# A change to a kernel

A Trainium2 kernel in raw Bass. Each change is traced through the code before it is run; then its result is given, and at the end why.

## The inputs

The reference program's inputs, by name, type and shape:

~~~text
x: float32 [4, 1024, 256]
ctx_1024: float32 [4, 77, 256]
mask_BxS_ff1: float32 [4, 1024]
mask_BxS2_ik0: int32 [4, 77]
L0_xattn_Ws: float32 [256, 256]
L0_xattn_W: float32 [256, 256]
L0_xattn_w: float32 [256, 1]
L0_xattn_b: float32 [1, 256]
L0_xattn_Wcw: float32 [1, 256]
L0_xattn_bcw: float32 [1]
L0_xattn_Wcb: float32 [1, 256]
L0_xattn_bcb: float32 [1]
L0_ffn_gate: float32 [256, 8]
L0_ffn_W1: float32 [8, 256, 1024]
L0_ffn_b1: float32 [8, 1024]
L0_ffn_W2: float32 [8, 1024, 256]
L0_ffn_b2: float32 [8, 256]
L0_ffn_Ws1: float32 [256, 1024]
L0_ffn_bs1: float32 [1024]
L0_ffn_Ws2: float32 [1024, 256]
L0_ffn_bs2: float32 [256]
~~~

## The kernel

This version passes the check below. Parts that the changes do not touch are left out, as marked.

~~~python
from contextlib import ExitStack
import concourse.bass as bass
from concourse import mybir
F32 = mybir.dt.float32
F32R = mybir.dt.float32r
BF16 = mybir.dt.bfloat16
I32 = mybir.dt.int32
U32 = mybir.dt.uint32
ALU = mybir.AluOpType
ACT = mybir.ActivationFunctionType
AX = mybir.AxisListType
P = 128
BANK = 512
EPS = 1e-5
NEG = 1e30
PAD = -3.0e38
CAP_FACTOR = 1.0
MIN_CAP = 8
RSQRT_MAGIC = 1597463007.0
FIRST_BIT = 29
BASE, TOP = 16512, 229344
EARLY_PAIR, LATE_SPLIT = 8, 8
FIRST_DIRECT = (4, 3, 3, 3, 2, 2, 2, 2)
AHEAD = 3
LAG = 2
LIST_FILL = (2, 3)
SPLIT_TERMS = ((1, 0), (0, 1), (0, 0))
ROUTE_PLACES = FIRST_BIT + 1 + 4
def tanh_blocks(B, UPB, C, T, G):
    rows = -(-T // G)
    blocks = []
    def block(units, k):
        pieces = [(r, G * k + r, c) for r in range(G) if G * k + r < T for c in range(C)]
        if len(units) == 1 or len(pieces) <= G:
            blocks.append((units, k, pieces))
        else:
            for c in range(C):
                blocks.append((units, k, [p for p in pieces if p[2] == c]))
    for bb in range(B):
        pair = tuple(range(bb * UPB, (bb + 1) * UPB))
        early = EARLY_PAIR if bb == 0 else 0
        late = LATE_SPLIT if bb == B - 1 else rows
        for k in range(early):
            block(pair[:1], k)
        for k in range(early, late):
            block(pair, k)
        for unit in pair[1:]:
            for k in range(early):
                block((unit,), k)
        for unit in pair:
            for k in range(late, rows):
                block((unit,), k)
    return blocks
def direct_pieces(n, units, pieces):
    if n < len(FIRST_DIRECT):
        return FIRST_DIRECT[n]
    if len(units) > 1:
        return 1 if n % 3 == 0 and len(pieces) > 2 else 0
    return 1
def work_order(blocks, B, UPB, C, M, J, E, XB, NH):
    UNITS = B * UPB
    LAST = len(blocks)
    va, vb = UNITS - 2, UNITS - 1
    passes = len(SPLIT_TERMS) * C
    order, slots = [], {}
    starts = [min(n for n in range(LAST) if UPB * bb in blocks[n][0]) for bb in range(B)]
    ends_at = {v: max(n for n in range(LAST) if v in blocks[n][0]) for v in range(UNITS)}
    def at_slots(base, places, stages):
        for place, steps in zip(places, stages, strict=True):
            slots.setdefault(base + place, []).extend(steps)
    def pre(v):
        return [[("x_stats", v)], [("x_guess", v), ("x_newton", v)], [("x_norm", v)], [("x_turn", v, c) for c in range(C)],
                [("x_turned", v, c) for c in range(C)], *[[("project", v, co)] for co in range(C)],
                *[[("feat", v, co)] for co in range(C)]]
    def tail(v):
        return [[("rho_out", v)], [("rho_turn", v)], [("att_shift", v)], [("att_exp", v)], [("weigh", v, 0)],
                [("weigh", v, 1), ("gate_in", v)], [("gates", v)], [("y_guess", v), ("y_newton", v)],
                [("y_norm", v), ("store_xn2", v)], [("y_turn", v, c) for c in range(C)],
                *[[("y_turned", v, c)] for c in range(C)], [("whole", v)], [("logits", v)],
                [("logits_out", v), ("logits_turn", v)], [("logits_shift", v)]]
    def probs_of(v):
        return [[("logits_exp", v)], [("router", v)]]
    def down_ends(v):
        steps = [("down_end", v, half) for half in range(2)]
        steps.append(("store_out", v))
        if v + XB < UNITS:
            steps.append(("load_x", v + XB))
        return steps
    first = pre(0)
    for steps in first[:2]:
# ... lines 91 to 95 left out
    for steps in first[2:5]:
        order.extend(steps)
    order += [("txt_bias", co) for co in range(C)]
    for steps in first[5:]:
# ... lines 100 to 106 left out
        before = starts[bb - 1]
# ... lines 108 to 119 left out
        begin, step = (starts[bb] + 15, 2.0) if bb + 1 < B else (starts[bb] + 14, 1.6)
# ... lines 121 to 126 left out
    def add(n):
        order.append(("add", n))
# ... lines 129 to 139 left out
    filler = [slots[n] for n in sorted(slots)]
    def fill(n=1):
        for _ in range(n):
            if filler:
                order.extend(filler.pop(0))
    def late_ffn(v):
        steps = []
        for m in range(M + 1):
            if m < M:
                steps.append([("up", v, m, 0, passes), ("gelu", v, m)])
            if m > 0:
                steps += [[("down", v, m - 1, 0, J // 2)], [("down", v, m - 1, J // 2, J)]]
        steps.append(down_ends(v))
        return steps
    filler += late_ffn(va) + late_ffn(vb)
    def split(ex):
        return [step for name in ("w1", "w2") for step in (("split_hi", name, ex), ("split_lo", name, ex))]
    end = tail(vb)
    end[7] = [("y_guess", vb), ("y_newton_last", vb)]
    order += [*end[0], *end[1], *end[2], ("att_exp", vb), ("logits_exp", va), *end[4], *end[5], *end[6], ("router", va), *end[7]]
    fill(5)
    for steps in (end[8], end[9]):
        order += steps
    fill(1)
    order += [*end[10], *end[11], *end[13]]
    fill(2)
    order += [("exp_again",), *end[12], *end[14], *end[15], ("logits_exp", vb)]
    fill(1)
    order += [("router", vb)]
    order += [("values",), ("load_expert", 0), *split(0), ("load_expert", 1)]
    for hf in range(NH):
        order += [("probs_turn", hf), ("probs_out", hf)]
    for bit in range(FIRST_BIT, -1, -1):
        order += [("count", bit), ("total", bit)]
        fill()
        order.append(("decide", bit))
    order += [("above",), ("total_above",)]
    fill()
    order.append(("left",))
    for name in ("equal", "chosen"):
        order += [("ranks", name), ("rank_total", name)]
        fill()
        order.append(("ranked", name))
    order.append(("slots_turn",))
    fill()
    order.append(("slots",))
    for ex in range(2):
        order.append(("mark", ex))
        fill(LIST_FILL[ex])
        for q in range(4):
            order += [("mark_slots", ex, q), ("list", ex, q)]
        order += [("listed", ex), ("fold", ex), ("folded", ex), ("gather", ex)]
    order.append(("load_b2",))
    def turn_gathered(ex):
        return [step for c in range(C) for step in (("g_turn", ex, c), ("g_hi", ex, c), ("g_lo", ex, c))]
    def up(ex, m):
        return [("e_up", ex, m), ("e_gelu", ex, m), ("e_hi", ex, m), ("e_lo", ex, m)]
# ... lines 197 to 201 left out
    for ex in range(E):
# ... lines 203 to 223 left out
def xattn_moe_kernel(nc, x, ctx_rows, ctx_mask, Ws, W, w, b, Wcw, bcw, Wcb, bcb,
                     gate, W1, b1, W2, b2, Ws1, bs1, Ws2, bs2, out, xn2_dram):
    B, S, D = x.shape
    T = ctx_rows.shape[1]
    E, _, H = W1.shape
    C = D // P
    M = H // P
    TOK = BANK
    J = TOK // P
    UPB = S // TOK
    UNITS = B * UPB
    NTOK = B * S
    NT = NTOK // P
    CAP = max(MIN_CAP, int(CAP_FACTOR * NTOK / E))
    A = CAP // P
    G = 4
    I = -(-T // G)
    R = G * I
    ZB, XB, UR = 4, 6, 4
    WIDTH = UPB * TOK
    JT = P // E
    NH = NT // JT
    HC = 4
    NL = 3
    assert D % P == 0 and CAP == TOK and I <= 32 and NT % JT == 0 and NH == 2 and UNITS % 2 == 0 and P % E == 0
    with ExitStack() as ctx:
        cursor = [BASE]
        def sb(name, shape, dt=F32, at=None):
            n = 1
            for k in shape[1:]:
                n *= k
            where = cursor[0] if at is None else at
            if at is None:
                cursor[0] += -(-n * (2 if dt == BF16 else 4) // 32) * 32
            return nc.alloc_sbuf_tensor_at(name, shape, dt, offset=where)
# ... lines 259 to 266 left out
        ident = sb("ident", [P, P])
        ones = sb("ones", [P, P])
        same_expert = sb("same_expert", [P, P])
        earlier_tile = sb("earlier_tile", [P, P])
# ... lines 271 to 277 left out
        NV = M * E + M + 4 * C
# ... lines 279 to 289 left out
        sm = sb("sm", [P, 2, 8, J])
        wb = sb("wb", [P, 2, 2, J])
        lg = sb("lg", [P, UNITS, J, E])
        lg_t = sb("lg_t", [P, 2, P])
        spare = sb("spare", [P, 2])
        probs = sb("probs", [P, NT, E])
        pt = sb("pt", [P, NH * P])
        eq = sb("eq", [P, NH * P])
        gt = sb("gt", [P, NH * P])
        scan = sb("scan", [P, NH * P])
        cur = sb("cur", [P, 4], I32)
        okbit = sb("okbit", [P, 2], I32)
        cnt = sb("cnt", [P, 8])
        off = sb("off", [P, NH])
        picked = sb("picked", [P, P])
        idx = sb("idx", [P, NL, A], I32)
        score = sb("score", [P, NL, A])
        first = cursor[0]
        z = sb("z", [P, ZB, G * C * TOK])
        feat = sb("feat", [P, 2, C, WIDTH])
        xn1 = sb("xn1", [P, J, D])
        xn2 = sb("xn2", [P, 2, J, D])
        tr_x = sb("tr_x", [P, C, TOK])
# ... lines 313 to 333 left out
        V = 5
# ... lines 335 to 362 left out
        banks = [ctx.enter_context(nc.psum_tensor(f"bank{i}", [P, BANK], F32)) for i in range(8)]
        RHO, UP, DOWN, MISC = (0, 1), (2, 3), (4, 5), (6, 7)
        va, vb = UNITS - 2, UNITS - 1
        LIST, SLOTS = MISC
        TOTAL = RHO[0]
        tot_ps = banks[TOTAL]
        SUM = {0: (4, 5), 1: (0, 1)}
# ... lines 370 to 372 left out
        LAST = len(blocks)
        batch_end = [max(n for n in range(LAST) if blocks[n][0][0] // UPB == bb) for bb in range(B)]
        unit_end = [max(n for n in range(LAST) if v in blocks[n][0]) for v in range(UNITS)]
        order = work_order(blocks, B, UPB, C, M, J, E, XB, NH)
        EMPTIES = {
            "vec_out": lambda: UP[0], "txt_t": lambda c: DOWN[c], "txt_bias": lambda co: UP[co],
            "wide_out": lambda i: DOWN[i], "x_turned": lambda v, c: MISC[c], "feat": lambda v, co: MISC[co],
            "rho_out": lambda v: RHO[v % 2], "att_shift": lambda v: MISC[0], "y_turned": lambda v, c: MISC[c],
            "logits_out": lambda v: MISC[0], "logits_shift": lambda v: MISC[1], "gelu": lambda v, m: UP[m % 2],
            "down_end": lambda v, half: DOWN[half], "probs_out": lambda hf: MISC[hf], "decide": lambda bit: TOTAL,
            "left": lambda: TOTAL, "ranked": lambda name: TOTAL, "slots": lambda: MISC[0], "listed": lambda ex: LIST,
            "folded": lambda ex: SLOTS, "g_lo": lambda ex, c: MISC[c], "e_gelu": lambda ex, m: UP[m % 2],
        }
        BY_DMA = ("load_x", "load_expert", "load_b2", "store_xn2", "store_out", "gather", "scatter")
        count, at = {}, {}
        for step in order:
            kind, args = step[0], step[1:]
            if kind in BY_DMA:
                continue
            name = f"bank{EMPTIES[kind](*args)}_empty" if kind in EMPTIES else kind
# ... lines 393 to 396 left out
        done_sem = {name: ctx.enter_context(nc.semaphore(name)) for name in count}
        final = {step[:3]: step for step in order if step[0] in ("up", "down")}
        def done(*step):
            name, n = at[step]
            return done_sem[name], n
        def signal(*step):
            return done_sem[at[step][0]]
        def semaphore(name):
            return ctx.enter_context(nc.semaphore(name))
        bank_empty = [done_sem[f"bank{i}_empty"] for i in range(8)]
        loaded = {name: semaphore(f"ld_{name}") for name in
# ... lines 408 to 410 left out
        xn2_stored = [semaphore(f"xn2_stored{v}") for v in range(UNITS)]
        stored = [semaphore(f"stored{v}") for v in range(UNITS)]
        gathered = [semaphore(f"gathered{k}") for k in range(2)]
        scattered = semaphore("scattered")
        consts = semaphore("consts")
        CONSTS = 11
        vector_link, pool_link = semaphore("vector_link"), semaphore("pool_link")
# ... lines 418 to 424 left out
        for name, src in vec_sources:
# ... lines 426 to 428 left out
        def x_rows(v):
            return x[v // UPB, (v % UPB) * TOK:(v % UPB + 1) * TOK, :].rearrange("(j p) d -> p j d", p=P)
        def bias_of(units, t, c):
            return txt_bias[:, c, units[0] // UPB * T + t:units[0] // UPB * T + t + 1]
        def feat_of(units, c):
            first = units[0] % UPB * TOK
            return feat[:, units[0] // UPB % 2, c, first:first + len(units) * TOK]
        block = ctx.enter_context(nc.Block())
        @block.sync
        def _(e):
# ... lines 439 to 442 left out
            for name, src in vec_sources:
                e.dma_start(vec_rows[col[name]:col[name] + src.shape[0], :], src).then_inc(loaded[name], 16)
            e.dma_start(mask_i, ctx_mask.rearrange("b t -> (b t)").partition_broadcast(P)).then_inc(loaded["mask"], 16)
            e.dma_start(bc[:, 0:1], bcw.partition_broadcast(P)).then_inc(loaded["bcw"], 16)
# ... lines 447 to 454 left out
            for step in order:
# ... lines 456 to 461 left out
                elif kind == "store_out":
                    v, = args
                    rows = out[v // UPB, (v % UPB) * TOK:(v % UPB + 1) * TOK, :]
                    e.wait_ge(*done("down_end", v, 0))
                    e.wait_ge(*done("down_end", v, 1))
                    e.dma_start(rows.rearrange("(j p) d -> p j d", p=P), x_ring[:, v % XB]).then_inc(stored[v], 16)
                elif kind == "load_x":
# ... lines 469 to 471 left out
                elif kind == "load_expert":
                    ex, = args
                    if ex == 0:
                        e.wait_ge(*done("router", vb))
                        e.wait_ge(*done("tanh", LAST - 1))
                        e.wait_ge(*done("rho", LAST - 1))
                        e.wait_ge(*done("y_turned", vb, C - 1))
                        e.wait_ge(xn2_stored[vb], 16)
                    else:
                        e.wait_ge(*done("split_lo", "w1", ex - 1))
# ... lines 482 to 490 left out
        def _(e):
            used = [0] * 8
            sums, begun = {}, set()
            left = {(v, r): sum(p[0] == r for units, _, pieces in blocks if v in units for p in pieces)
                    for v in range(UNITS) for r in range(G)}
            def take(bank):
                if used[bank]:
                    e.wait_ge(bank_empty[bank], used[bank])
                used[bank] += 1
                return banks[bank]
            def turn_four(dst, src, c):
                for j in range(J):
                    ins = e.transpose(dst[:, j * P:(j + 1) * P], src[:, j, c * P:(c + 1) * P], ident[:])
                return ins
            for step in order:
# ... lines 506 to 530 left out
                elif kind == "x_turn":
                    v, c = args
                    e.wait_ge(*done("x_norm", v))
                    turn_four(take(MISC[c]), xn1, c).then_inc(signal(*step), 1)
                elif kind == "project":
                    v, co = args
# ... lines 537 to 578 left out
                elif kind == "y_turn":
                    v, c = args
                    e.wait_ge(*done("y_norm", v))
                    turn_four(take(MISC[c]), xn2[:, v % 2], c).then_inc(signal(*step), 1)
                elif kind == "logits":
                    v, = args
# ... lines 585 to 596 left out
                elif kind == "logits_turn":
                    v, = args
                    e.wait_ge(*done("logits_out", v))
                    e.transpose(take(MISC[1])[:, 0:P], lg_t[:, v % 2], ident[:]).then_inc(signal(*step), 1)
                elif kind == "up":
                    v, m, first, end = args
# ... lines 603 to 619 left out
                        dst = take(DOWN[half]) if m == 0 and j % 2 == 0 else banks[DOWN[half]]
                        ins = e.matmul(dst[:, j % 2 * D:(j % 2 + 1) * D], u[:, m % UR, j * P:(j + 1) * P], ws2_sb[:, m, :],
                                       start=m == 0 and j % 2 == 0, stop=m == M - 1, skip_group_check=True)
                    ins.then_inc(signal(*step), 1)
                elif kind == "probs_turn":
                    hf, = args
                    e.wait_ge(*done("router", vb))
                    e.transpose(take(MISC[hf])[:, 0:P], probs[:, hf * JT:(hf + 1) * JT, :].rearrange("p t e -> p (t e)"),
                                ident[:]).then_inc(signal(*step), 1)
                elif kind in ("total", "total_above"):
                    if kind == "total":
                        e.wait_ge(*done("count", *args))
                    else:
                        e.wait_ge(*done("above"))
                    e.matmul(take(TOTAL)[:, 0:1], same_expert[:], cnt[:, 0:1], start=True, stop=True).then_inc(signal(*step), 1)
                elif kind == "rank_total":
                    e.wait_ge(*done("ranks", *args))
                    e.wait_ge(*done("earlier"))
                    dst = take(TOTAL)
                    e.matmul(dst[:, 0:1], earlier_tile[:], cnt[:, 2:3], start=True, stop=True)
                    e.matmul(dst[:, 1:2], same_expert[:], cnt[:, 2:3], start=True, stop=False)
                    e.matmul(dst[:, 1:2], earlier_tile[:], cnt[:, 3:4], start=False, stop=True).then_inc(signal(*step), 1)
                elif kind == "slots_turn":
                    e.wait_ge(*done("ranked", "chosen"))
                    dst = take(MISC[0])
                    for hf in range(NH):
                        ins = e.transpose(dst[:, hf * P:(hf + 1) * P], scan[:, hf * P:(hf + 1) * P], ident[:])
                    ins.then_inc(signal(*step), 1)
                elif kind == "list":
                    ex, q = args
                    e.wait_ge(*done("mark", ex))
                    e.wait_ge(*done("mark_slots", ex, q))
                    dst = take(LIST) if q == 0 else banks[LIST]
                    for tile in range(q * NT // 4, (q + 1) * NT // 4):
                        g = tile % G
                        ins = e.matmul(dst[32 * g:32 * g + 32, 0:P], pick[:, tile, :], onehot[:, tile, :],
                                       start=tile < G, stop=tile >= NT - G)
                    ins.then_inc(signal(*step), 1)
                elif kind == "fold":
                    ex, = args
                    e.wait_ge(*done("listed", ex))
                    e.matmul(take(SLOTS)[:, 0:V * A], picked[:], fold[:, 0:V * A], start=True,
                             stop=True).then_inc(signal(*step), 1)
                elif kind == "g_turn":
                    ex, c = args
                    e.wait_ge(gathered[ex % 2], 16 * A * (ex // 2 + 1))
                    turn_four(take(MISC[c]), xg[:, ex % 2], c).then_inc(signal(*step), 1)
                elif kind == "e_up":
                    ex, m = args
# ... lines 669 to 694 left out
        def _(e):
            for step in order:
                kind, args = step[0], step[1:]
                if kind == "tanh":
# ... lines 699 to 714 left out
                    e.wait_ge(*done("add", n))
                    e.activation(part, part, ACT.Tanh).then_inc(signal(*step), 1)
                elif kind == "att_exp":
                    v, = args
# ... lines 719 to 742 left out
                elif kind == "split_hi":
# ... lines 744 to 746 left out
                    if ex == 1:
                        e.wait_ge(*done(*final["up", vb, M - 1]))
                        e.wait_ge(*done(*final["down", vb, M - 1]))
                        e.wait_ge(stored[va], 16)
                        e.wait_ge(stored[vb], 16)
                    elif ex > 1:
                        e.wait_ge(*done("e_down", ex - 2, M - 1))
                    e.activation(parts[:, 0], raw[:], ACT.Copy).then_inc(signal(*step), 1)
                elif kind == "g_hi":
                    ex, c = args
                    e.wait_ge(*done("g_turn", ex, c))
                    if ex < 2:
                        e.wait_ge(*done(*final["up", va, M - 1]))
                        e.wait_ge(*done(*final["up", vb, M - 1]))
                        e.wait_ge(*done("logits", vb))
                    else:
                        e.wait_ge(*done("e_up", ex - 2, M - 1))
                    e.activation(xg_s[:, ex % 2, 0, c, :], banks[MISC[c]][:], ACT.Copy).then_inc(signal(*step), 1)
                elif kind == "e_gelu":
                    ex, m = args
# ... lines 767 to 780 left out
        def _(e):
            linked = 0
            def link(ins):
                nonlocal linked
                linked += 1
                ins.then_inc(pool_link, 1)
            e.memset(ident[:], 0.0).then_inc(consts, 1)
            e.wait_ge(consts, 1)
            e.affine_select(out=ident[:], in_=ident[:], compare_op=ALU.not_equal, fill=1.0, base=0, pattern=[[-1, P]],
                            channel_multiplier=1).then_inc(consts, 1)
            e.memset(ones[:], 1.0).then_inc(consts, 1)
            e.memset(spare[:], 0.0).then_inc(consts, 1)
# ... lines 793 to 795 left out
            e.iota(iota_slot[:], [[1, P]], base=0, channel_multiplier=0,
                   allow_small_or_imprecise_dtypes=True).then_inc(consts, 1)
            e.iota(iota_a[:], [[1, A]], base=0, channel_multiplier=0,
                   allow_small_or_imprecise_dtypes=True).then_inc(consts, 1)
            e.iota(tok_part[:], [[0, 2]], base=0, channel_multiplier=1,
                   allow_small_or_imprecise_dtypes=True).then_inc(consts, 1)
            e.iota(tok_tile[:], [[1, NT]], base=0, channel_multiplier=0,
                   allow_small_or_imprecise_dtypes=True).then_inc(consts, 1)
            for step in order:
                kind, args = step[0], step[1:]
                if kind in ("x_newton", "y_newton"):
# ... lines 807 to 824 left out
                            link(ins)
                        else:
                            ins.then_inc(signal(*step), 1)
                    if kind == "y_newton":
                        e.wait_ge(pool_link, linked)
                        e.tensor_tensor(ry, ry, scale[:, v % 2], ALU.mult).then_inc(signal(*step), 1)
                elif kind == "earlier":
                    e.wait_ge(*done("router_consts"))
                    e.affine_select(out=earlier_tile[:], in_=same_expert[:], compare_op=ALU.is_gt, fill=0.0, base=0,
                                    pattern=[[1, P]], channel_multiplier=-1).then_inc(signal(*step), 1)
                elif kind == "values":
                    e.wait_ge(*done("router", vb))
                    e.wait_ge(*done("tanh", LAST - 1))
                    e.wait_ge(*done("rho", LAST - 1))
                    e.wait_ge(*done("y_turned", vb, C - 1))
                    e.wait_ge(xn2_stored[vb], 16)
                    e.memset(pick[:], 0.0)
                    e.wait_ge(consts, CONSTS)
                    e.tensor_copy(vals[:, :, :, 0], tok_tile[:].unsqueeze(2).broadcast_to([P, NT, E]))
# ... lines 844 to 858 left out
                elif kind == "gather":
# ... lines 860 to 868 left out
                    for a in range(A):
                        where = bass.IndirectOffsetOnAxis(idx[:, ex % NL, a:a + 1].bitcast(U32), 0)
                        e.indirect_dma_start(xg[:, ex % 2, a, :], None, xn2_dram[:, :], where).then_inc(gathered[ex % 2], 16)
                elif kind == "scatter":
                    ex, = args
# ... lines 874 to 885 left out
        def _(e):
            linked = 0
            def link(ins):
                nonlocal linked
                linked += 1
                ins.then_inc(vector_link, 1)
            def normalise(src, dst, mean, factor):
                for j in range(J):
                    ins = e.tensor_scalar(dst[:, j, :], src[:, j, :], mean[:, j:j + 1], factor[:, j:j + 1], ALU.subtract, ALU.mult)
                return ins
            def rsqrt_guess(ry, ve):
                link(e.tensor_scalar(ry.bitcast(I32), ve.bitcast(I32), 1, None, ALU.logical_shift_right))
                e.wait_ge(vector_link, linked)
                return e.tensor_scalar(ry.bitcast(I32), ry.bitcast(I32), -1.0, RSQRT_MAGIC, ALU.mult, ALU.add)
            for step in order:
# ... lines 901 to 934 left out
                elif kind == "x_turned":
                    v, c = args
                    e.wait_ge(*done("x_turn", v, c))
                    if v > 0:
                        e.wait_ge(*done("project", v - 1, C - 1))
                    e.tensor_copy(tr_x[:, c, :], banks[MISC[c]][:]).then_inc(signal(*step), 1)
                elif kind == "txt_bias":
                    co, = args
                    e.wait_ge(*done("ctx_project", co))
                    e.wait_ge(*done("vec_out"))
                    e.tensor_scalar(txt_bias[:, co, :], banks[UP[co]][:, 0:B * T],
                                    vec[:, col["b"] + co:col["b"] + co + 1], None, ALU.add).then_inc(signal(*step), 1)
                elif kind == "feat":
                    v, co = args
# ... lines 949 to 1048 left out
                elif kind == "gate_in":
# ... lines 1050 to 1056 left out
                    e.wait_ge(vector_link, linked)
                    e.tensor_tensor(g, g, bc[:].unsqueeze(2).broadcast_to([P, 2, J]), ALU.add).then_inc(signal(*step), 1)
                elif kind == "y_guess":
                    v, = args
# ... lines 1061 to 1078 left out
                elif kind == "y_newton_last":
# ... lines 1080 to 1082 left out
                    for i in range(3):
# ... lines 1084 to 1090 left out
                        e.wait_ge(vector_link, linked)
                    e.tensor_tensor(ry, ry, scale[:, v % 2], ALU.mult).then_inc(signal(*step), 1)
                elif kind == "y_norm":
                    v, = args
                    e.wait_ge(*done("y_newton" if v < vb else "y_newton_last", v))
                    if v > 1:
                        e.wait_ge(*done("y_turn", v - 2, C - 1))
# ... lines 1098 to 1109 left out
                elif kind == "y_turned":
# ... lines 1111 to 1117 left out
                    e.wait_ge(vector_link, linked)
                    e.tensor_tensor(tr[:, v % 2, 1, c, :], src[:], hi.bitcast(F32), ALU.subtract).then_inc(signal(*step), 1)
                elif kind == "logits_out":
                    v, = args
                    e.wait_ge(*done("logits", v))
                    if v > 1:
                        e.wait_ge(*done("logits_turn", v - 2))
                    e.tensor_copy(lg_t[:, v % 2], banks[MISC[0]][:, 0:P]).then_inc(signal(*step), 1)
                elif kind == "logits_shift":
                    v, = args
# ... lines 1128 to 1134 left out
                elif kind == "router":
                    v, = args
                    total, inverse = sm[:, v % 2, 4, :], sm[:, v % 2, 5, :]
                    e.wait_ge(*done("logits_exp", v))
                    link(e.tensor_reduce(total, lg[:, v], AX.X, ALU.add))
                    e.wait_ge(vector_link, linked)
                    link(e.reciprocal(inverse, total))
                    e.wait_ge(vector_link, linked)
                    e.tensor_tensor(probs[:, v * J:(v + 1) * J, :], lg[:, v], inverse.unsqueeze(2).broadcast_to([P, J, E]),
                                    ALU.mult).then_inc(signal(*step), 1)
                elif kind == "down_end":
                    v, half = args
# ... lines 1147 to 1150 left out
                        ins = e.scalar_tensor_tensor(out=xs, in0=banks[DOWN[half]][:, j % 2 * D:(j % 2 + 1) * D],
                                                     scalar=shift[:, v, j:j + 1], in1=xs, op0=ALU.add, op1=ALU.add)
                    ins.then_inc(signal(*step), 1)
                elif kind == "probs_out":
                    hf, = args
                    e.wait_ge(*done("probs_turn", hf))
                    e.tensor_copy(pt[:, hf * P:(hf + 1) * P], banks[MISC[hf]][:, 0:P]).then_inc(signal(*step), 1)
                elif kind == "count":
                    bit, = args
                    if bit == FIRST_BIT:
                        e.memset(cur[:, 0:1], 0)
                        link(e.memset(cur[:, 1:2], 1 << FIRST_BIT))
                        e.wait_ge(*done("probs_out", 0))
                        e.wait_ge(*done("probs_out", NH - 1))
                        candidate = linked
                    e.wait_ge(vector_link, candidate)
                    e.tensor_scalar(gt[:], pt[:], cur[:, 1:2].bitcast(F32), None, ALU.is_ge, ALU.add,
                                    accum_out=cnt[:, 0:1]).then_inc(signal(*step), 1)
                elif kind == "decide":
                    bit, = args
                    e.wait_ge(*done("total", bit))
                    e.tensor_scalar(okbit[:, 0:1], tot_ps[:, 0:1], float(CAP), float(1 << bit),
                                    ALU.is_ge, ALU.mult).then_inc(signal(*step), 1)
                    e.wait_ge(*done("decide", bit))
                    if bit:
                        link(e.scalar_tensor_tensor(out=cur[:, 1:2], in0=okbit[:, 0:1], scalar=1 << (bit - 1),
                                                    in1=cur[:, 0:1], op0=ALU.bitwise_or, op1=ALU.bitwise_or))
                        candidate = linked
                    ins = e.tensor_tensor(cur[:, 0:1], okbit[:, 0:1], cur[:, 0:1], ALU.bitwise_or)
                    link(ins)
                elif kind == "above":
                    e.wait_ge(vector_link, linked)
                    e.tensor_scalar(gt[:], pt[:], cur[:, 0:1].bitcast(F32), None, ALU.is_gt, ALU.add,
                                    accum_out=cnt[:, 0:1]).then_inc(signal(*step), 1)
                elif kind == "left":
                    e.wait_ge(*done("total_above"))
                    link(e.tensor_scalar(eq[:], pt[:], cur[:, 0:1].bitcast(F32), None, ALU.is_equal))
                    e.tensor_scalar(cnt[:, 1:2], tot_ps[:, 0:1], -1.0, float(CAP), ALU.mult,
                                    ALU.add).then_inc(signal(*step), 1)
                elif kind == "ranks":
                    name, = args
                    src = eq if name == "equal" else gt
                    e.wait_ge(vector_link, linked)
                    if name == "chosen":
                        e.wait_ge(*done("ranked", "equal"))
                    for hf in range(NH):
                        part = slice(hf * P, (hf + 1) * P)
                        ins = e.tensor_tensor_scan(scan[:, part], src[:, part], src[:, part], 0.0, ALU.add, ALU.bypass)
                    link(ins)
                    e.wait_ge(vector_link, linked)
                    e.tensor_copy(cnt[:, 2:2 + NH], scan[:].rearrange("p (h k) -> p h k",
                                                                      h=NH)[:, :, P - 1]).then_inc(signal(*step), 1)
                elif kind == "ranked":
                    name, = args
                    e.wait_ge(*done("rank_total", name))
                    link(e.tensor_copy(off[:], tot_ps[:, 0:NH]))
                    e.wait_ge(vector_link, linked)
                    if name == "equal":
                        e.wait_ge(*done("left"))
                        for hf in range(NH):
                            part = slice(hf * P, (hf + 1) * P)
                            ins = e.tensor_scalar(scan[:, part], scan[:, part], off[:, hf:hf + 1], cnt[:, 1:2], ALU.add, ALU.is_le)
                        link(ins)
                        e.wait_ge(vector_link, linked)
                        link(e.tensor_tensor(eq[:], eq[:], scan[:], ALU.mult))
                        e.wait_ge(vector_link, linked)
                        ins = e.tensor_tensor(gt[:], gt[:], eq[:], ALU.add)
                        ins.then_inc(signal(*step), 1)
                    else:
                        for hf in range(NH):
                            part = slice(hf * P, (hf + 1) * P)
                            ins = e.scalar_tensor_tensor(out=scan[:, part], in0=scan[:, part], scalar=off[:, hf:hf + 1],
                                                         in1=gt[:, part], op0=ALU.add, op1=ALU.mult)
                        ins.then_inc(signal(*step), 1)
                elif kind == "slots":
                    e.wait_ge(*done("slots_turn"))
                    e.wait_ge(*done("tanh", LAST - 1))
                    e.wait_ge(*done("rho", LAST - 1))
                    e.wait_ge(xn2_stored[vb], 16)
                    e.tensor_scalar(slot_i[:], banks[MISC[0]][:, 0:NT * E], -1.0, None, ALU.add).then_inc(signal(*step), 1)
                    e.wait_ge(*done("slots"))
                    link(e.tensor_scalar(eq[:].bitcast(I32), slot_i[:], P - 1, None, ALU.bitwise_and))
                    link(e.tensor_scalar(gt[:].bitcast(I32), slot_i[:], P.bit_length() - 1, None, ALU.arith_shift_right))
# ... lines 1234 to 1237 left out
                elif kind == "mark":
# ... lines 1239 to 1246 left out
                    e.tensor_tensor(pick[:, :, 0:V * A].rearrange("p t (v a) -> p t v a", v=V),
                                    in_tile[:].unsqueeze(2).broadcast_to([P, NT, V, A]),
                                    vals[:, :, ex, :].unsqueeze(3).broadcast_to([P, NT, V, A]),
                                    ALU.mult).then_inc(signal(*step), 1)
                elif kind == "mark_slots":
                    ex, q = args
# ... lines 1253 to 1255 left out
                    e.tensor_tensor(onehot[:, tiles, :], slot_c[:, tiles, ex:ex + 1].broadcast_to([P, NT // 4, P]),
                                    iota_slot_h[:].unsqueeze(1).broadcast_to([P, NT // 4, P]),
                                    ALU.is_equal).then_inc(signal(*step), 1)
                elif kind == "listed":
                    ex, = args
                    e.wait_ge(*done("list", ex, 3))
                    if ex > 0:
                        e.wait_ge(*done("fold", ex - 1))
                    e.tensor_copy(picked[:], banks[LIST][:, 0:P]).then_inc(signal(*step), 1)
                elif kind == "folded":
                    ex, = args
# ... lines 1267 to 1289 left out
                elif kind == "e_out":
# ... lines 1291 to 1297 left out
                    for a in range(A):
                        bank = SUM[k][a // 2]
                        ins = e.tensor_tensor(y[:, k, a, :], banks[bank][:, a % 2 * D:(a % 2 + 1) * D], b2_rep[:, ex, :], ALU.add)
                        if a % 2 == 1:
                            ins.then_inc(bank_empty[bank], 1)
                            e.wait_ge(bank_empty[bank], count[f"bank{bank}_empty"] + ex // 2 + 1)
                        else:
                            link(ins)
                            e.wait_ge(vector_link, linked)
                        e.tensor_scalar(y[:, k, a, :], y[:, k, a, :], score[:, ex % NL, a:a + 1], None,
                                        ALU.mult).then_inc(signal(*step), 1)
_INS = ['x', 'ctx_1024', 'mask_BxS2_ik0', 'L0_xattn_Ws', 'L0_xattn_W', 'L0_xattn_w', 'L0_xattn_b', 'L0_xattn_Wcw',
        'L0_xattn_bcw', 'L0_xattn_Wcb', 'L0_xattn_bcb', 'L0_ffn_gate', 'L0_ffn_W1', 'L0_ffn_b1', 'L0_ffn_W2',
        'L0_ffn_b2', 'L0_ffn_Ws1', 'L0_ffn_bs1', 'L0_ffn_Ws2', 'L0_ffn_bs2']
def kernel(**inputs):
# ... lines 1313 to 1317 left out
    arrays, args = {}, []
    for name in _INS:
        a = _np.ascontiguousarray(inputs[name])
        arrays[f"in_{name}_dram"] = a
        args.append(nc.dram_tensor(f"in_{name}_dram", a.shape, _mybir.dt.from_np(a.dtype), kind="ExternalInput").ap())
    shape = tuple(inputs['x'].shape)
    out = nc.dram_tensor("out_0_dram", shape, _mybir.dt.float32, kind="ExternalOutput").ap()
    xn2 = nc.dram_tensor("xn2_dram", (shape[0] * shape[1], shape[2]), _mybir.dt.float32, kind="Internal").ap()
# ... lines 1326 to 1329 left out
~~~

## The check

Each version is built for the chip and then run in the instruction-level simulator with its race detector on. The run must end, and the outputs must be finite and agree with the reference within bounds. A version can fail by a data race, a semaphore race, a deadlock, NaN or inf, wrong values, a read of memory that it has not written, or a refusal by the build. The simulator fills memory that was never written with NaN and refuses most reads of bytes that still belong to an earlier tile. The race detector takes semaphore waits and drains, with what follows from them, as order. Queue order serves between TensorE's matmuls and transposes, except in the row-tile case below; on another engine it does not order a compute instruction's write after an earlier compute instruction's read, whatever the distance. It also counts as data races, when nothing orders them, two engines on one PSUM bank and 32-partition quadrant, reads included; two matmuls from different row tiles of one tiling mode into one bank and quadrant; and two Pool instructions in which different Q7 cores both read or both write the same 16 partitions, the cores being counted from each operand's start partition. A wait on an engine's compute instruction covers its earlier compute instructions. Most reads of SBUF or PSUM bytes last written under another tensor's name are refused, padding included.

## Change 1, to the kernel above

~~~diff
--- before.py
+++ after.py
@@ -17,15 +17,15 @@
 CAP_FACTOR = 1.0
 MIN_CAP = 8
 RSQRT_MAGIC = 1597463007.0
-FIRST_BIT = 29
+THRESHOLD_BITS, DIGIT = 30, 2
 BASE, TOP = 16512, 229344
 EARLY_PAIR, LATE_SPLIT = 8, 8
 FIRST_DIRECT = (4, 3, 3, 3, 2, 2, 2, 2)
 AHEAD = 3
 LAG = 2
+BY_VECTOR = ("down_end", "store_out", "load_x")
 LIST_FILL = (2, 3)
 SPLIT_TERMS = ((1, 0), (0, 1), (0, 0))
-ROUTE_PLACES = FIRST_BIT + 1 + 4
 def tanh_blocks(B, UPB, C, T, G):
     rows = -(-T // G)
     blocks = []
@@ -156,30 +156,31 @@
         return [step for name in ("w1", "w2") for step in (("split_hi", name, ex), ("split_lo", name, ex))]
     end = tail(vb)
     end[7] = [("y_guess", vb), ("y_newton_last", vb)]
-    order += [*end[0], *end[1], *end[2], ("att_exp", vb), ("logits_exp", va), *end[4], *end[5], *end[6], ("router", va), *end[7]]
-    fill(5)
-    for steps in (end[8], end[9]):
-        order += steps
+    ended = []
+    def fill_chain(n):
+        for _ in range(n):
+            steps = filler.pop(0)
+            ended.extend(step for step in steps if step[0] in BY_VECTOR)
+            order.extend(step for step in steps if step[0] not in BY_VECTOR)
+    order += [*end[0], *end[1], *end[2], ("att_exp", vb), ("logits_exp", va)]
+    fill_chain(1)
+    order += [*end[4], *end[5], *end[6], *end[7]]
+    fill_chain(3)
+    order += [("exp_again",), *end[8], *end[9], *ended]
     fill(1)
-    order += [*end[10], *end[11], *end[13]]
-    fill(2)
-    order += [("exp_again",), *end[12], *end[14], *end[15], ("logits_exp", vb)]
+    order += [*end[10], *end[11], *end[13], *end[12], ("router", va)]
     fill(1)
-    order += [("router", vb)]
+    order += [*end[14], *end[15], ("logits_exp", vb), ("router", vb)]
     order += [("values",), ("load_expert", 0), *split(0), ("load_expert", 1)]
     for hf in range(NH):
         order += [("probs_turn", hf), ("probs_out", hf)]
-    for bit in range(FIRST_BIT, -1, -1):
+    for bit in range(THRESHOLD_BITS - DIGIT, -1, -DIGIT):
         order += [("count", bit), ("total", bit)]
-        fill()
+        fill(2)
         order.append(("decide", bit))
-    order += [("above",), ("total_above",)]
-    fill()
-    order.append(("left",))
-    for name in ("equal", "chosen"):
-        order += [("ranks", name), ("rank_total", name)]
-        fill()
-        order.append(("ranked", name))
+    order += [("masks",), ("ranks",), ("rank_total",)]
+    fill(2)
+    order += [("offsets",), ("ranked",)]
     order.append(("slots_turn",))
     fill()
     order.append(("slots",))
@@ -245,6 +246,7 @@
     NH = NT // JT
     HC = 4
     NL = 3
+    CANDIDATES = (1 << DIGIT) - 1
     assert D % P == 0 and CAP == TOK and I <= 32 and NT % JT == 0 and NH == 2 and UNITS % 2 == 0 and P % E == 0
     with ExitStack() as ctx:
         cursor = [BASE]
@@ -296,11 +298,15 @@
         pt = sb("pt", [P, NH * P])
         eq = sb("eq", [P, NH * P])
         gt = sb("gt", [P, NH * P])
-        scan = sb("scan", [P, NH * P])
-        cur = sb("cur", [P, 4], I32)
-        okbit = sb("okbit", [P, 2], I32)
-        cnt = sb("cnt", [P, 8])
-        off = sb("off", [P, NH])
+        scan = sb("scan", [P, 2, NH * P])
+        cur = sb("cur", [P, 1], I32)
+        digit = sb("digit", [P, 1], I32)
+        reached = sb("reached", [P, CANDIDATES], I32)
+        candidate = sb("candidate", [P, CANDIDATES], I32)
+        steps_of = sb("steps_of", [P, THRESHOLD_BITS // DIGIT, CANDIDATES], I32)
+        turns_of = sb("turns_of", [P, THRESHOLD_BITS // DIGIT, CANDIDATES], I32)
+        cnt = sb("cnt", [P, CANDIDATES])
+        off = sb("off", [P, 4])
         picked = sb("picked", [P, P])
         idx = sb("idx", [P, NL, A], I32)
         score = sb("score", [P, NL, A])
@@ -380,7 +386,7 @@
             "rho_out": lambda v: RHO[v % 2], "att_shift": lambda v: MISC[0], "y_turned": lambda v, c: MISC[c],
             "logits_out": lambda v: MISC[0], "logits_shift": lambda v: MISC[1], "gelu": lambda v, m: UP[m % 2],
             "down_end": lambda v, half: DOWN[half], "probs_out": lambda hf: MISC[hf], "decide": lambda bit: TOTAL,
-            "left": lambda: TOTAL, "ranked": lambda name: TOTAL, "slots": lambda: MISC[0], "listed": lambda ex: LIST,
+            "offsets": lambda: TOTAL, "slots": lambda: MISC[0], "listed": lambda ex: LIST,
             "folded": lambda ex: SLOTS, "g_lo": lambda ex, c: MISC[c], "e_gelu": lambda ex, m: UP[m % 2],
         }
         BY_DMA = ("load_x", "load_expert", "load_b2", "store_xn2", "store_out", "gather", "scatter")
@@ -626,24 +632,21 @@
                     e.wait_ge(*done("router", vb))
                     e.transpose(take(MISC[hf])[:, 0:P], probs[:, hf * JT:(hf + 1) * JT, :].rearrange("p t e -> p (t e)"),
                                 ident[:]).then_inc(signal(*step), 1)
-                elif kind in ("total", "total_above"):
-                    if kind == "total":
-                        e.wait_ge(*done("count", *args))
-                    else:
-                        e.wait_ge(*done("above"))
-                    e.matmul(take(TOTAL)[:, 0:1], same_expert[:], cnt[:, 0:1], start=True, stop=True).then_inc(signal(*step), 1)
+                elif kind == "total":
+                    bit, = args
+                    e.wait_ge(*done("count", bit))
+                    e.matmul(take(TOTAL)[:, 0:CANDIDATES], same_expert[:], cnt[:], start=True, stop=True).then_inc(signal(*step), 1)
                 elif kind == "rank_total":
-                    e.wait_ge(*done("ranks", *args))
+                    e.wait_ge(*done("ranks"))
                     e.wait_ge(*done("earlier"))
                     dst = take(TOTAL)
-                    e.matmul(dst[:, 0:1], earlier_tile[:], cnt[:, 2:3], start=True, stop=True)
-                    e.matmul(dst[:, 1:2], same_expert[:], cnt[:, 2:3], start=True, stop=False)
-                    e.matmul(dst[:, 1:2], earlier_tile[:], cnt[:, 3:4], start=False, stop=True).then_inc(signal(*step), 1)
+                    e.matmul(dst[:, 0:2], earlier_tile[:], scan[:, :, NH * P - 1], start=True, stop=True)
+                    e.matmul(dst[:, 2:3], same_expert[:], scan[:, 0, NH * P - 1:NH * P], start=True, stop=True).then_inc(signal(*step), 1)
                 elif kind == "slots_turn":
-                    e.wait_ge(*done("ranked", "chosen"))
+                    e.wait_ge(*done("ranked"))
                     dst = take(MISC[0])
                     for hf in range(NH):
-                        ins = e.transpose(dst[:, hf * P:(hf + 1) * P], scan[:, hf * P:(hf + 1) * P], ident[:])
+                        ins = e.transpose(dst[:, hf * P:(hf + 1) * P], scan[:, 0, hf * P:(hf + 1) * P], ident[:])
                     ins.then_inc(signal(*step), 1)
                 elif kind == "list":
                     ex, q = args
@@ -831,7 +834,13 @@
                 elif kind == "earlier":
                     e.wait_ge(*done("router_consts"))
                     e.affine_select(out=earlier_tile[:], in_=same_expert[:], compare_op=ALU.is_gt, fill=0.0, base=0,
-                                    pattern=[[1, P]], channel_multiplier=-1).then_inc(signal(*step), 1)
+                                    pattern=[[1, P]], channel_multiplier=-1)
+                    e.memset(cur[:], 0)
+                    for place in range(THRESHOLD_BITS // DIGIT):
+                        for i in range(CANDIDATES):
+                            e.memset(steps_of[:, place, i:i + 1], (i + 1) << (place * DIGIT))
+                            ins = e.memset(turns_of[:, place, i:i + 1], (i + 1 ^ i) << (place * DIGIT))
+                    ins.then_inc(signal(*step), 1)
                 elif kind == "values":
                     e.wait_ge(*done("router", vb))
                     e.wait_ge(*done("tanh", LAST - 1))
@@ -1157,71 +1166,50 @@
                     e.tensor_copy(pt[:, hf * P:(hf + 1) * P], banks[MISC[hf]][:, 0:P]).then_inc(signal(*step), 1)
                 elif kind == "count":
                     bit, = args
-                    if bit == FIRST_BIT:
-                        e.memset(cur[:, 0:1], 0)
-                        link(e.memset(cur[:, 1:2], 1 << FIRST_BIT))
+                    if bit == THRESHOLD_BITS - DIGIT:
                         e.wait_ge(*done("probs_out", 0))
                         e.wait_ge(*done("probs_out", NH - 1))
-                        candidate = linked
-                    e.wait_ge(vector_link, candidate)
-                    e.tensor_scalar(gt[:], pt[:], cur[:, 1:2].bitcast(F32), None, ALU.is_ge, ALU.add,
-                                    accum_out=cnt[:, 0:1]).then_inc(signal(*step), 1)
+                        e.wait_ge(*done("earlier"))
+                        link(e.tensor_copy(candidate[:], steps_of[:, bit // DIGIT, :]))
+                    e.wait_ge(vector_link, linked)
+                    for i in range(CANDIDATES):
+                        ins = e.tensor_scalar(gt[:], pt[:], candidate[:, i:i + 1].bitcast(F32), None, ALU.is_ge, ALU.add,
+                                              accum_out=cnt[:, i:i + 1])
+                    ins.then_inc(signal(*step), 1)
                 elif kind == "decide":
                     bit, = args
                     e.wait_ge(*done("total", bit))
-                    e.tensor_scalar(okbit[:, 0:1], tot_ps[:, 0:1], float(CAP), float(1 << bit),
-                                    ALU.is_ge, ALU.mult).then_inc(signal(*step), 1)
+                    e.scalar_tensor_tensor(out=reached[:], in0=tot_ps[:, 0:CANDIDATES], scalar=float(CAP),
+                                           in1=turns_of[:, bit // DIGIT, :], op0=ALU.is_ge, op1=ALU.mult).then_inc(signal(*step), 1)
                     e.wait_ge(*done("decide", bit))
+                    e.tensor_tensor(digit[:], reached[:, 0:1], reached[:, 1:2], ALU.bitwise_xor)
+                    link(e.tensor_tensor(cur[:], reached[:, 2:3], cur[:], ALU.bitwise_xor))
+                    e.wait_ge(vector_link, linked)
+                    link(e.tensor_tensor(cur[:], digit[:], cur[:], ALU.bitwise_xor))
+                    e.wait_ge(vector_link, linked)
                     if bit:
-                        link(e.scalar_tensor_tensor(out=cur[:, 1:2], in0=okbit[:, 0:1], scalar=1 << (bit - 1),
-                                                    in1=cur[:, 0:1], op0=ALU.bitwise_or, op1=ALU.bitwise_or))
-                        candidate = linked
-                    ins = e.tensor_tensor(cur[:, 0:1], okbit[:, 0:1], cur[:, 0:1], ALU.bitwise_or)
-                    link(ins)
-                elif kind == "above":
-                    e.wait_ge(vector_link, linked)
-                    e.tensor_scalar(gt[:], pt[:], cur[:, 0:1].bitcast(F32), None, ALU.is_gt, ALU.add,
-                                    accum_out=cnt[:, 0:1]).then_inc(signal(*step), 1)
-                elif kind == "left":
-                    e.wait_ge(*done("total_above"))
+                        link(e.tensor_tensor(candidate[:], steps_of[:, bit // DIGIT - 1, :], cur[:].broadcast_to([P, CANDIDATES]),
+                                             ALU.bitwise_or))
+                elif kind == "masks":
+                    e.tensor_scalar(gt[:], pt[:], cur[:, 0:1].bitcast(F32), None, ALU.is_gt)
                     link(e.tensor_scalar(eq[:], pt[:], cur[:, 0:1].bitcast(F32), None, ALU.is_equal))
-                    e.tensor_scalar(cnt[:, 1:2], tot_ps[:, 0:1], -1.0, float(CAP), ALU.mult,
-                                    ALU.add).then_inc(signal(*step), 1)
                 elif kind == "ranks":
-                    name, = args
-                    src = eq if name == "equal" else gt
-                    e.wait_ge(vector_link, linked)
-                    if name == "chosen":
-                        e.wait_ge(*done("ranked", "equal"))
-                    for hf in range(NH):
-                        part = slice(hf * P, (hf + 1) * P)
-                        ins = e.tensor_tensor_scan(scan[:, part], src[:, part], src[:, part], 0.0, ALU.add, ALU.bypass)
-                    link(ins)
-                    e.wait_ge(vector_link, linked)
-                    e.tensor_copy(cnt[:, 2:2 + NH], scan[:].rearrange("p (h k) -> p h k",
-                                                                      h=NH)[:, :, P - 1]).then_inc(signal(*step), 1)
+                    e.wait_ge(vector_link, linked)
+                    e.tensor_tensor_scan(scan[:, 0, :], gt[:], gt[:], 0.0, ALU.add, ALU.bypass)
+                    e.tensor_tensor_scan(scan[:, 1, :], eq[:], eq[:], 0.0, ALU.add, ALU.bypass).then_inc(signal(*step), 1)
+                elif kind == "offsets":
+                    e.wait_ge(*done("rank_total"))
+                    e.tensor_copy(off[:, 0:3], tot_ps[:, 0:3]).then_inc(signal(*step), 1)
                 elif kind == "ranked":
-                    name, = args
-                    e.wait_ge(*done("rank_total", name))
-                    link(e.tensor_copy(off[:], tot_ps[:, 0:NH]))
-                    e.wait_ge(vector_link, linked)
-                    if name == "equal":
-                        e.wait_ge(*done("left"))
-                        for hf in range(NH):
-                            part = slice(hf * P, (hf + 1) * P)
-                            ins = e.tensor_scalar(scan[:, part], scan[:, part], off[:, hf:hf + 1], cnt[:, 1:2], ALU.add, ALU.is_le)
-                        link(ins)
-                        e.wait_ge(vector_link, linked)
-                        link(e.tensor_tensor(eq[:], eq[:], scan[:], ALU.mult))
-                        e.wait_ge(vector_link, linked)
-                        ins = e.tensor_tensor(gt[:], gt[:], eq[:], ALU.add)
-                        ins.then_inc(signal(*step), 1)
-                    else:
-                        for hf in range(NH):
-                            part = slice(hf * P, (hf + 1) * P)
-                            ins = e.scalar_tensor_tensor(out=scan[:, part], in0=scan[:, part], scalar=off[:, hf:hf + 1],
-                                                         in1=gt[:, part], op0=ALU.add, op1=ALU.mult)
-                        ins.then_inc(signal(*step), 1)
+                    e.wait_ge(*done("offsets"))
+                    e.scalar_tensor_tensor(out=scan[:, 0, :], in0=scan[:, 0, :], scalar=off[:, 0:1], in1=gt[:],
+                                           op0=ALU.add, op1=ALU.mult)
+                    link(e.tensor_tensor(off[:, 3:4], off[:, 1:2], off[:, 2:3], ALU.add))
+                    e.wait_ge(vector_link, linked)
+                    link(e.scalar_tensor_tensor(out=scan[:, 1, :], in0=scan[:, 1, :], scalar=off[:, 3:4], in1=eq[:],
+                                                op0=ALU.add, op1=ALU.mult))
+                    e.wait_ge(vector_link, linked)
+                    e.tensor_tensor(scan[:, 0, :], scan[:, 0, :], scan[:, 1, :], ALU.add).then_inc(signal(*step), 1)
                 elif kind == "slots":
                     e.wait_ge(*done("slots_turn"))
                     e.wait_ge(*done("tanh", LAST - 1))
~~~

### Trace

1. The diff in order.
 - Constants: `FIRST_BIT` and `ROUTE_PLACES` go; `THRESHOLD_BITS, DIGIT = 30, 2` and `BY_VECTOR` arrive.
 - `work_order`: `fill_chain` defers vector-side steps into `ended`; `exp_again` and `("router", va)` move; the bit loop has 15 trips with `fill(2)`; `masks`, `ranks`, `rank_total`, `offsets`, `ranked` replace the two-name rank stages.
 - Buffers: `scan` doubles; `digit`, `reached`, `candidate`, `steps_of`, `turns_of` are new; `cur`, `cnt`, `off` are reshaped.
 - `EMPTIES`: `offsets` replaces `left` and `ranked` on bank 0.
 - TensorE: `total` is 3 columns wide, `rank_total` has two matmuls, `slots_turn` reads `scan[:, 0]`.
 - Pool: `earlier` gains the table memsets.
 - VectorE: `count`, `decide`, `masks`, `ranks`, `offsets`, `ranked` are rewritten.

2. Digit arithmetic. `range(28, -1, -2)` gives 28, 26, ..., 0, so `bit // DIGIT` is 14, 13, ..., 0, inside the 15 places. `(i + 1 ^ i)` parses as `(i+1)^i`: 1, 3, 1. The reached candidates form a prefix, and the xor gives 0, 1, 1^3=2, 1^3^1=3: the right digit. The largest table value is 3<<28 = 805306368, below 2^31 and exact in fp32. The Trainium skill says the VectorE computes in fp32, so the `tensor_copy` of `steps_of` and the `is_ge`/`mult` into int32 stay exact. Xor and or pass raw bits. At bit 0 `cur` is complete and no candidate is made. Sound.

3. Who writes the new buffers first? `cur`, `steps_of` and `turns_of` are written by Pool in `earlier`, whose increment now rides on the last memset; a wait covers the earlier Pool instructions, `affine_select` among them. The first `count` has `e.wait_ge(*done("earlier"))` before its copy, and all later VectorE readers follow it. All Pool operands start at partition 0, so the same core serves the same partitions. `candidate` is copied and linked, then `wait_ge(vector_link, linked)` precedes its use. `cnt` is filled in all three columns before `total`. Closed.

4. `decide` hazards. `reached` is written and then awaited through `done("decide", bit)`. `digit` carries no increment, but the next instruction, `link(... cur ...)`, is awaited, which covers it. The second xor is linked and awaited before `candidate` is written. Old readers of `candidate` and `gt` are the three count instructions, complete through count, total, `wait_ge(*done("total", bit))`. At the next count, `linked` covers the candidate write. The next trip rewrites `reached` and `digit` after waits that cover their readers. Closed.

5. Do the three `tensor_scalar` of `count` race on `gt`? Each writes all of `gt[:]` with no wait between: same-engine write after write. None reads `gt`, and the contents are not read until `masks` rewrites them after the last decide. The check names a write after an earlier read as unordered by a queue; no such pair exists here, since the `cnt` columns are disjoint and `candidate` is only read. Whether overlapping writes on one in-order engine are reported is not stated. The Trainium skill says VectorE is strict FIFO and that an unheld next op may start early, which is no completion guarantee. The final value cannot matter, yet a report stays possible. This remains an open risk.

6. Bank 0 accounting. `total` takes bank 0 15 times and `rank_total` once; `decide` and `offsets` empty it 15 times and once. Each increment sits on the instruction that reads `tot_ps`. `take` waits for the number of earlier takes, and `count` is derived from `order`, so `e_out` shifts with it. `masks` has no signal, and no `done("masks")` is awaited. Closed.

7. `rank_total`. The first matmul writes columns 0:2 from `scan[:, :, 255]`, the second column 2 with `start=True`. The Trainium skill says that clears bits over the bank, not data, and nothing accumulates afterwards. `scan` comes from two scans, the second signalled, and `done("ranks")` covers both. Closed.

8. Rank meaning. The old scan ran per half; the new one runs over 256 columns, so tile t and tile t+16 become adjacent in rank. Slots for `gt` are rank plus earlier tiles' `gt`; slots for `eq` add earlier `eq` and all `gt` of that expert. Slots are unique from 1 upwards, so each expert's set is unchanged and only its list order moves. Surplus ties get a slot above 512, giving `>> 7` of at least 4, outside `iota_a` 0..3, if lines 1239 to 1246 compare with it (left out). Tie choice changes only when fp32 probabilities are exactly equal at the threshold, which is rare.

9. `ranked` hazards. `scan[:, 0]` is rewritten in place after `done("offsets")`, which follows `rank_total`, so TensorE has read it. `off[:, 3:4]` is linked and awaited, covering the `scan[:, 0]` write. `scan[:, 1]` is linked and awaited before the sum. `slots` rewrites `eq` and `gt` only after `slots_turn`, hence after `ranked`. Closed.

10. Does `fill_chain` deadlock? A deferred `down_end(u)` may stand behind `down(va, 0)`, whose `take(DOWN[half])` waits for it. On VectorE only steps through `y_norm(vb)` precede it. Their TensorE inputs, such as `rho_turn`, come before the fills, so VectorE reaches `down_end` without the blocked TensorE. `y_turn` then follows. The DOWN banks are emptied only by `down_end`, in unchanged order. `router(va)` keeps its place before `router(vb)` and is needed only by the probability steps. No cycle appears.

11. Fill counts. Before: 9+30+4+5 = 48; now 4+1+1+30+3+5 = 44. The remaining filler must be issued in lines 197 to 223, left out. `y_turned(vb)` now follows 5 fills instead of 6; its waits are left out too. The moved names show no printed use of `ROUTE_PLACES`.

12. Space: `scan` adds 1024 bytes, the tables 384, `reached` and `candidate` 64, a growth of 1472 bytes. The total cannot be formed.

13. Weighing. No certain fault emerges. The riskiest new access is the repeated write of `gt` in `count`; its useful reader is protected by total, decide and the rewrite in `masks`. The shared tables are closed by `e.wait_ge(*done("earlier"))`. Smaller risks are a report on the overlapping writes and the unseen filler drain. The forecast is a pass.

Verdict before the run: it passes the check (chance of passing: 71 in 100).

### Result

The version failed with a data race.

~~~text
RaceCondition: Single-core race (core 0)
WRITE(gt_89) without proper synchronization with prior op WRITE(gt_89) which is DVE instruction #1209, but this WRITE is only synchronized with DVE instructions through #1208.
Prior Instruction I-9020 : DVE TensorScalarPtr wait:S[vector_link]>=200 out=[dt.float32@gt_89_set:[[256, 128], [1, 256]], dt.float32@cnt_97_set:[[3, 128], [1, 1]]] in=[dt.float32@pt_87_set:[[256, 128], [1, 256]], dt.float32@candidate_94_set:[[3, 128], [1, 1]]] op0=AluOpType.is_ge reverse0=False op1=AluOpType.add reverse1=False apply_transpose=False is_tensor_scalar_addr=False is_scalar_tensor_tensor=False is_tensor_tensor_scan=False negate_second_output=False 
Current Instruction I-9021 : DVE TensorScalarPtr out=[dt.float32@gt_89_set:[[256, 128], [1, 256]], dt.float32@cnt_97_set+1:[[3, 128], [1, 1]]] in=[dt.float32@pt_87_set:[[256, 128], [1, 256]], dt.float32@candidate_94_set+1:[[3, 128], [1, 1]]] op0=AluOpType.is_ge reverse0=False op1=AluOpType.add reverse1=False apply_transpose=False is_tensor_scalar_addr=False is_scalar_tensor_tensor=False is_tensor_tensor_scan=False negate_second_output=False 
~~~

## Trying a fix

Step 5 left this pair open. I-9020 and I-9021 are the first two `tensor_scalar` of one `count`, writing `cnt` columns 0 and 1 but both all of `gt_89`; order reaches only #1208, not #1209. Each of the three needs its own mask destination.

~~~diff
--- before.py
+++ after.py
@@ -1174,5 +1174,5 @@
                     e.wait_ge(vector_link, linked)
                     for i in range(CANDIDATES):
-                        ins = e.tensor_scalar(gt[:], pt[:], candidate[:, i:i + 1].bitcast(F32), None, ALU.is_ge, ALU.add,
+                        ins = e.tensor_scalar((gt[:], eq[:], scan[:, 0, :])[i], pt[:], candidate[:, i:i + 1].bitcast(F32), None, ALU.is_ge, ALU.add,
                                               accum_out=cnt[:, i:i + 1])
                     ins.then_inc(signal(*step), 1)
~~~

The three masks now land in `gt`, `eq` and `scan[:, 0, :]`, each 256 columns wide and idle until `masks` and `ranks` overwrite them. The next round's writes follow `total` and `decide`, so they are ordered too. No semaphore count or space total changes. What remains is a fault that this stop hid, in the rank stages or in the moved steps around left-out lines; a pass is more likely. Chance of passing: 85 in 100.

The patched version passed the check.

The run confirms that separate destinations close the overlap and that it hid no other fault that the check reports; the patched version was not run on a chip. That `eq` and `scan` are idle during the counts rests in part on left-out lines; the pass is the evidence for those. It cures the fault, adds no wait and keeps the three counts back to back. "Each of the three needs its own mask destination" is too strong: a `link` and a wait between trips would also order them. The tuple holds three entries, so a larger `DIGIT` would need more.

## Why change 1 failed

The deciding rule is in the check's statement: waits and drains, with what follows from them, make order, and among compute instructions queue order serves only between TensorE's matmuls and transposes, except in the row-tile case. Two VectorE writes to the same bytes with neither between them therefore race.

The passing kernel had one such write per `count`, and the next followed `e.wait_ge(*done("total", bit))`.

A chip would likely lose nothing (not run): the code never reads these `gt` values, and `masks` rewrites `gt` after all counts have completed.

The trace in hindsight. Step 5 stood at the right lines, then left the pair as "an open risk". It took the check's sentence about a write after an earlier read as the whole rule and claimed that the treatment of overlapping writes "is not stated". The check's sentences on waits, drains and TensorE queue order already leave a VectorE write pair unordered, so the loop was enough to decide before the run. Step 13 then let the dead value weigh for a pass, but a dead value does not excuse a write pair in a race check.

Step 8 speaks of "tile t+16", and the printed lines support it: `CAP == TOK` and `NH == 2` in the assert, with `JT = P // E`, leave only `E` = 8, so `JT` is 16. The fill counts 48 and 44 and the 1472 bytes recount correctly. Step 4 counts the three count instructions among the readers of `gt`; they only write it. Step 10 says that the DOWN banks are emptied only by `down_end`. `EMPTIES` also names `txt_t` and `wide_out` for them, and `e_out` empties banks 4 and 5; among the printed steps that `fill_chain` moves, only `down_end` does.

To carry over. When one VectorE instruction becomes a loop, check every output of each trip, the discarded main output beside `accum_out` included, for overlap with the earlier trips. Under this check such a pair needs a wait, a drain or separate buffers, even if nobody reads the data.
